# A change to a kernel

A Trainium2 kernel in raw Bass. Each change is traced through the code before it is run; then its result is given, and at the end why.

## The inputs

From the reference program:

~~~python
kernel_name = 'mk_conv_preact_d4_conv_nchw8_r2_9cd7cc'
~~~

The reference program's inputs, by name, type and shape:

~~~text
x: float32 [16, 8, 256, 256]
L1_conv_ln_gamma: float32 [128]
L1_conv_ln_beta: float32 [128]
L1_conv_in_proj_w: float32 [512, 128]
L1_conv_conv_w: float32 [256, 1, 4]
L1_conv_conv_b: float32 [256]
L1_conv_x_proj_w: float32 [72, 256]
L1_conv_dt_proj_w: float32 [256, 8]
L1_conv_dt_proj_b: float32 [256]
L1_conv_A_log: float32 [256, 32]
L1_conv_D: float32 [256]
L1_conv_out_proj_w: float32 [128, 256]
L2_conv_weight: float32 [8, 8, 3, 3]
L2_conv_bias: float32 [8]
L3_conv_weight: float32 [8, 8, 3, 3]
L3_conv_bias: float32 [8]
~~~

## The kernel

This version passes the check below. Parts that the changes do not touch are left out, as marked.

~~~python
from contextlib import ExitStack
import concourse.bass as bass
from concourse import mybir
F32 = mybir.dt.float32
BF16 = mybir.dt.bfloat16
ALU = mybir.AluOpType
ACT = mybir.ActivationFunctionType
P = 128
B, C, H, W = 16, 8, 256, 256
R = 4
TH, TW = H // R, W // R
L = TH * TW
BAND = H // (P // C)
NB = H // BAND
BANDS = BAND // R
T = 512
NC = L // T
TROWS = T // TW
CB = T // W
DI = 256
NH = DI // P
S = 32
DTR = 8
TAPS = 4
PAD = TAPS - 1
XR = 2 * S + DTR
ER = 2 * 3 * C
BORDER = -2.0
EPS = 1e-5
RING = 2
AHEAD = 4
C_GROUP, C_RING = 2, 4
A_RING = 3
LAG = 3
GS = 5
LOG_EXP = "natural_log_exp_and_others"
CENTER, VAR, OUT = 0, 1, 5
X_AT, Z_AT = ((4, 6, 7, 8), (9, 10, 11, 12)), ((13,), (14,))
XPROJ, DT_AT = (17, 18), ((20,), (22,))
SKIP, GATE, STORE_X2 = 2, 3, OUT + 1
SCALE, LAYER_NORM, BASE = VAR - 1, VAR + 2, 8
SILU, SPLIT_REST, SPLIT_MID, SPLIT_LO, STORE_C = 15, 18, 20, 20, 19
SPLUS_IN, SOFTPLUS, SUM_DT, DT_X, NEXT_G1 = (21, 22), 23, (23, 25), (26, 28), 30
PLACES = ((15, 16, 19, 21), (23, 24, 25, 26), (28, 30, S + 2, S + 2))
CONV_AT = {}
# ... lines 46 to 49 left out
MEAN_AT = {"joint": (0, 23), "z1": (3, 29), "x1": (6, 24)}
VAR_AT = {"joint": (0, 26), "z1": (4, 0), "x1": (6, 26)}
DIL_SLOTS = (6, 8, 10, 12, 14, 16, 19)
PADDED_AT = ((0, 29), (4, 4))
LOAD_Z = (0, STORE_X2 + 1)
# ... lines 55 to 57 left out
NORMS = {"raw_first": (RAW, RAW + 1), "x1_first": (X1, X1 + 1), "joint": (RAW, Z0 + 1), "z1": (Z1, Z1 + 1),
         "x1": (X1, X1 + 1), "z0_last": (Z0, Z0 + 1), "z1_last": (Z1, Z1 + 1)}
def tensor_extras(c, s):
    at_state = {("center", c): [CENTER], ("var", c): [VAR], ("out", c): [OUT, OUT], ("xproj", c): XPROJ}
    for half in range(NH):
        at_state["x", c, half] = X_AT[half]
        at_state["z", c, half] = Z_AT[half]
        at_state["dt", c, half] = DT_AT[half]
    work = [(part, use) for use, states in at_state.items() for part, at in enumerate(states) if at == s]
    for (n, k), states in CONV_AT.items():
        work += [(part, ("conv", n, k)) for part, at in enumerate(states) if at == c * S + s]
    for name in MEAN_AT:
        if MEAN_AT[name] == (c, s):
            work.append((0, ("gn_mean", name)))
        if VAR_AT[name] == (c, s):
            work.append((0, ("gn_var", name)))
    return work
def n_parts(use):
    return {"x": TAPS, "conv": 4, "conv_last": 4, "out": NH, "out_last": NH, "xproj": NH}.get(use[0], 1)
def bank_of(use):
    return 0 if use[0] in ("center", "var", "x", "z", "xproj", "dt") else 1
FIRST_USES = [("gn_mean", "raw_first"), ("gn_var", "raw_first"), ("gn_mean", "x1_first"), ("gn_var", "x1_first"),
              ("center", -1), ("var", -1), ("x", -1, 0), ("x", -1, 1), ("z", -1, 0), ("z", -1, 1), ("xproj", -1),
              ("dt", -1, 0), ("dt", -1, 1)]
BODY_USES = [use for c in range(NC) for s in range(S) for part, use in tensor_extras(c, s)
             if part == n_parts(use) - 1]
LAST_USES = ([("out_last", 0), ("gn_mean", "z0_last"), ("gn_var", "z0_last")] + [("conv_last", 0, k) for k in range(NC)]
             + [("gn_mean", "z1_last"), ("gn_var", "z1_last")] + [("conv_last", 1, k) for k in range(NC)])
BY_BANK = [[[use for use in uses if bank_of(use) == bank] for uses in (FIRST_USES, BODY_USES, LAST_USES)]
           for bank in range(2)]
def build(nc, x, scan_w, conv_w, const, out):
    x1_dram = nc.dram_tensor("x1_dram", (C, TH, R, R, TW), F32, kind="Internal").ap()
    x2_dram = nc.dram_tensor("x2_dram", (TH, P, TW), F32, kind="Internal").ap()
    c_dram = nc.dram_tensor("c_dram", (2, S, T), F32, kind="Internal").ap()
    with ExitStack() as ctx:
        def sb(name, shape, dt=F32):
            return ctx.enter_context(nc.sbuf_tensor(name, shape, dt))
        def ps(name, shape):
            return ctx.enter_context(nc.psum_tensor(name, shape, F32))
        def sem(name):
            return ctx.enter_context(nc.semaphore(name))
        center_m = sb("center_m", [P, P])
        mean_m = sb("mean_m", [P, P])
        ident = sb("ident", [P, P])
        group_m = sb("group_m", [P, P])
        group_z = sb("group_z", [P, P])
        halo_keep = sb("halo_keep", [P, 4])
        select = sb("select", [3 * S, S * P], BF16)
        w_x = sb("w_x", [P, TAPS, DI])
        w_z = sb("w_z", [P, DI])
        w_xp = sb("w_xp", [P, NH, XR])
        w_dt = sb("w_dt", [2 * S + DTR, DI])
        w_out = sb("w_out", [P, NH, P])
        conv_bias = sb("conv_bias", [P, NH])
        dt_bias = sb("dt_bias", [P, NH])
        d_skip = sb("d_skip", [P, NH])
        a_neg = sb("a_neg", [P, NH * S])
# ... lines 115 to 122 left out
        x1 = sb("x1", [P, L])
# ... lines 124 to 139 left out
        cen = sb("cen", [P, T])
        sq = sb("sq", [P, T])
        rstd = sb("rstd", [P, T])
        xz = sb("xz", [P, 2, NH, T])
        xc = sb("xc", [P, 2, NH, T])
        zs = sb("zs", [P, 2, NH, T])
        dt = sb("dt", [P, 2, NH, T])
        dtx = sb("dtx", [P, 2, NH, T])
        rest = sq[0:S, :]
        parts = sb("parts", [S, 3, T], BF16)
        c_rows = dt_rows = cen
        b_parts = sb("b_parts", [3 * S, 2, T], BF16)
        u_in = sb("u_in", [P, RING, NH, T])
        h = sb("h", [P, RING, NH, T])
        hc = sb("hc", [P, RING, NH, T])
        c_sb = sb("c_sb", [P, C_RING, C_GROUP, T])
        carry = sb("carry", [P, NH, S])
        proj_ps = ps("proj_ps", [P, T])
        side_ps = ps("side_ps", [P, T])
        b_ps = ps("b_ps", [P, T])
        a_ps = ps("a_ps", [P, A_RING, T])
        y_ps = ps("y_ps", [P, NH, T])
        weights_in = sem("weights_in")
# ... lines 163 to 165 left out
        setup_a = sem("setup_a")
# ... lines 167 to 192 left out
        lo_done = sem("part_lo")
        parts_in = sem("parts_moved")
        exp_done = sem("dt_exp")
        ln_done = sem("dt_ln")
        dt_done = sem("dt_done")
        dtx_done = sem("dtx_done")
        b_cast = sem("b_broadcast")
        c_stored = sem("c_rows_stored")
        c_in = [sem(f"c_group_in{r}") for r in range(C_RING)]
        u_made = sem("state_input")
        a_made = sem("decay")
        h_done = sem("h_done")
        kept = sem("carry_kept")
        hc_done = sem("hc_done")
        summed = sem("y_summed")
        skip_done = sem("y_plus_skip")
        gated = sem("y_gated")
        block = ctx.enter_context(nc.Block())
        def used(b, *use):
            first, body, last = BY_BANK[bank_of(use)]
            if use in first:
                return first.index(use) + 1
            if use in last:
                return len(first) + B * len(body) + last.index(use) + 1
            return b * len(body) + len(first) + body.index(use) + 1
        def read(b, *use):
            return used(b, *use) + 1
        def norm_number(b, name):
            if name in ("raw_first", "x1_first"):
                return ("raw_first", "x1_first").index(name)
            if name in ("z0_last", "z1_last"):
                return 2 + 3 * B + ("z0_last", "z1_last").index(name)
            return b * 3 + 2 + ("joint", "z1", "x1").index(name)
        def chunk(b, c, n=1):
            return (b * NC + (c + 1)) * n
        def state(b, c, s, n=1):
            return (b * (NC * S) + (c * S + s + 1 + AHEAD)) * n
        def start_ahead(engine, *semaphores, n=1):
            for semaphore in semaphores:
                engine.sem_inc(semaphore, AHEAD * n)
        def kept_state(b, c, s):
            return b * ((NC - 1) * S) + (c * S + s + 1)
        def behind(c, s, n):
            at = c * S + s - n
            return at // S, at % S
        def a_slot(s_at, half):
            n = s_at * NH + half
            return n % A_RING if n < UNITS - UNITS % A_RING else n - (UNITS - UNITS % A_RING)
        def a_free(b, c, s, half):
            n = (c * S + s) * NH + half
            slot, at = a_slot(c * S + s, half), n - 1
            while a_slot(at % UNITS // NH, at % NH) != slot:
                at -= 1
            return b * UNITS + at + 1 + AHEAD * NH
        def c_loads(b, c, k):
            return ((b * NC + c) * GROUPS + k) // C_RING * 16 + 16
        N_WEIGHTS = 33
        UNITS, GROUPS = NC * S * NH, S // C_GROUP
        SETUP_V = 4 + TAPS + 2 * (9 + 6)
        SETUP_P = 8
        DIL_AT = [4 + 6 * (k + 1) + 1 + (k == BANDS - 1) for k in range(BANDS)]
        DIL = DIL_AT[-1]
        @block.sync
        def _(sp):
            def load(dst, src):
                sp.dma_start(dst, src).then_inc(weights_in, 16)
# ... lines 259 to 282 left out
            for n in range(2):
# ... lines 284 to 286 left out
                load(w_edge[n][ER:ER + 1, :], conv_w[f"bias{n}"])
            sp.dma_start(x1[0:3 * S, :], const["select"]).then_inc(select_in, 16)
            def load_raw(image):
                img = x[bass.ds(image, 1)].rearrange("o c (g r) w -> (o c g) (r w)", r=BAND)
                sp.dma_start(raw[:, 1:BAND + 1, :], img).then_inc(raw_in, 16)
                sp.dma_start(raw[1:P, 0:1, :], img[0:P - 1, (BAND - 1) * W:]).then_inc(raw_in, 16)
                sp.dma_start(raw[0:P - 1, BAND + 1:, :], img[1:P, 0:W]).then_inc(raw_in, 16)
            def store_x1_rows(number, k):
                sp.wait_ge(dil, number * DIL + DIL_AT[k])
                sp.dma_start(x1_dram.rearrange("c (g l) r q w -> l (c g) r (q w)", l=BANDS)[k],
                             vmax[:, :, 0:W]).then_inc(x1_rows_out, 16)
            def load_x1(number):
                sp.wait_ge(x1_rows_out, number * (BANDS * 16) + BANDS * 16)
                for ch in range(C):
                    sp.dma_start(x1[ch * R * R:(ch + 1) * R * R, :].rearrange("p (t w) -> p t w", w=TW),
                                 x1_dram[ch].rearrange("t r q w -> (r q) t w")).then_inc(x1_in, 16)
            def move_parts(b, c):
                sp.wait_ge(lo_done, chunk(b, c + 1))
                for k in range(3):
                    if k == 2:
                        sp.wait_ge(c_stored, chunk(b, c + 1, 16))
                    sp.dma_start(b_parts[k * S:(k + 1) * S, (c + 1) % 2, :], parts[:, k, :]).then_inc(parts_in, 16)
            def store_c(b, c):
                sp.wait_ge(hi_done, chunk(b, c + 1))
                sp.dma_start(c_dram[(c + 1) % 2], c_rows[S:2 * S, :]).then_inc(c_stored, 16)
            def load_c(b, c, k):
                if k >= C_RING:
                    sp.wait_ge(hc_done, state(b, c, (k - C_RING) * C_GROUP + C_GROUP - 1))
                rows = c_dram[(c + k // GROUPS) % 2, k % GROUPS * C_GROUP:(k % GROUPS + 1) * C_GROUP, :]
                sp.dma_start(c_sb[:, k % C_RING], rows.partition_broadcast(P)).then_inc(c_in[k % C_RING], 16)
            def store_x2(b, use):
                c = use[1]
                sp.wait_ge(side_emptied, read(b, *use))
                if c == 1:
                    sp.wait_ge(z_in, b * (BANDS * 16) + BANDS * 16)
                at = (c - 1) % NC
                sp.dma_start(x2_dram[at * TROWS:(at + 1) * TROWS].rearrange("t p w -> p t w"),
                             x2[:, (c + 1) % 2].rearrange("p (t w) -> p t w", w=TW)).then_inc(x2_out, 16)
            def load_z(b):
                sp.wait_ge(x2_out, chunk(b, 0, 16) + 16)
                for k in range(BANDS):
                    sp.dma_start(z[k * C * R:(k + 1) * C * R, :].rearrange("p (g w) -> p g w", g=NB),
                                 z_source(k)).then_inc(z_in, 16)
            def z_source(k):
                return x2_dram.rearrange("t p w -> t (p w)").rearrange("(g l) (m v) -> l m g v", l=BANDS, v=W)[k]
            def load_edge(b, n, k, conv="conv"):
                if k < 2:
                    sp.wait_ge(padded_done, b * 2 + n + 1)
                else:
                    sp.wait_ge(side_filled, used(b, conv, n, k - 2))
                for dw in range(3):
                    sp.dma_start(edge[dw * C:(dw + 1) * C, k % 2, :].rearrange("p (g w) -> p g w", w=W),
                                 padded[P - C * R + R - 1:P:R, CB * k:CB * (k + 1), dw:dw + W]).then_inc(edge_in[k % 2], 16)
                    sp.dma_start(edge[(3 + dw) * C:(4 + dw) * C, k % 2, :].rearrange("p (g w) -> p g w", w=W),
                                 padded[0:C * R:R, CB * k + 2:CB * (k + 1) + 2, dw:dw + W]).then_inc(edge_in[k % 2], 16)
            def store_output(b, image, conv="conv"):
                sp.wait_ge(side_emptied, read(b, conv, 1, NC - 1))
                for k in range(BANDS):
                    for r in range(R):
                        rows = raw[k * C * R + r:(k + 1) * C * R:R, 1:BAND + 1, :]
                        sp.dma_start(out_rows(image, k * R + r), rows).then_inc(stored, 16)
            def out_rows(image, r):
                return out[bass.ds(image, 1)].rearrange("o c (g r) w -> r (o c) g w", r=BAND)[r]
# ... lines 350 to 353 left out
            load_raw(0)
            for k in range(BANDS):
                store_x1_rows(0, k)
            sp.wait_ge(setup_a, 2)
            load_x1(0)
            store_c(0, -1)
            move_parts(0, -1)
            for k in range(C_RING):
                load_c(0, 0, k)
            sp.sem_inc(stored, BAND * 16)
            with sp.Fori(0, B) as b:
                image_ahead, image_behind = sp.snap((b + 1) % B), sp.snap((b + (B - 1)) % B)
                for c in range(NC):
                    for s in range(S):
                        if (c, s) == (0, 0):
                            sp.wait_ge(stored, b * (BAND * 16) + BAND * 16)
                            load_raw(image_ahead)
                        if s == STORE_X2:
                            store_x2(b, ("out", c))
                        if (c, s) == LOAD_Z:
                            load_z(b)
                        if s == STORE_C:
                            store_c(b, c)
                        if s == SPLIT_LO:
                            move_parts(b, c)
                        if s % C_GROUP == C_GROUP - 1:
                            load_c(b, c, s // C_GROUP + C_RING)
                        if s == DIL_SLOTS[-1] and 1 <= c <= BANDS:
                            store_x1_rows(b + 1, c - 1)
                        if (c, s) == X1_LOAD:
                            sp.wait_ge(base_done, chunk(b, NC - 1))
                            load_x1(b + 1)
                        for n in range(2):
                            if (c, s) == PADDED_AT[n]:
                                load_edge(b, n, 0)
                                load_edge(b, n, 1)
                            for k in range(2, NC):
# ... lines 391 to 395 left out
            store_x2(B, ("out_last", 0))
            load_z(B)
            for n in range(2):
                for k in range(NC):
                    load_edge(B, n, k, "conv_last")
            store_output(B, B - 1, "conv_last")
            sp.wait_ge(stored, (B + 2) * BAND * 16)
            for r in range(C_RING):
                sp.wait_ge(c_in[r], c_loads(B, 0, r))
        @block.gpsimd
        def _(pool):
            pool.memset(w_edge[0][:, :], 0.0).then_inc(edge_zero, 1)
            pool.memset(w_edge[1][:, :], 0.0).then_inc(edge_zero, 1)
            pool.memset(raw[:, :, :], 0.0).then_inc(setup_p, 1)
            pool.memset(padded[:, :, :], 0.0).then_inc(setup_p, 1)
            pool.memset(edge[:, :, :], 1.0).then_inc(setup_p, 1)
            pool.memset(z[:, :], 0.0).then_inc(setup_p, 1)
            for nothing in (xc[:, 1], zs[:, 1], x2[:, 1, :], hc[:, :, :, :]):
                pool.memset(nothing, 0.0).then_inc(setup_p, 1)
            def scale_tokens(b, c):
                pool.wait_ge(rstd_done, chunk(b, c + 1))
                pool.tensor_tensor(cen[:, :], cen[:, :], rstd[:, :], ALU.mult).then_inc(scaled, 1)
            def make_base(b, c):
                pool.wait_ge(g1_done, chunk(b, c + 1))
                pool.wait_ge(x2_out, chunk(b, c, 16) + 16)
                at = (c + 1) % NC
                pool.tensor_tensor(x2[:, at % 2], x1[:, at * T:(at + 1) * T], g1[:, :], ALU.add).then_inc(base_done, 1)
            def softplus_sum(b, c, half):
                pool.wait_ge(ln_done, chunk(b, c + 1))
                pool.tensor_tensor(dt[:, (c + 1) % 2, half], xz[:, 0, half], xz[:, 1, half],
                                   ALU.add).then_inc(dt_done, 1)
            def dt_times_x(b, c, half):
                pool.wait_ge(dt_done, chunk(b, c + 1, NH) - (NH - 1 - half))
                pool.wait_ge(silu_done, chunk(b, c + 1))
                at = (c + 1) % 2
                pool.tensor_tensor(dtx[:, at, half], dt[:, at, half], xc[:, at, half], ALU.mult).then_inc(dtx_done, 1)
            pool.wait_ge(g1_done, 1)
            pool.tensor_tensor(x2[:, 0], x1[:, 0:T], g1[:, :], ALU.add).then_inc(base_done, 1)
            scale_tokens(0, -1)
            for half in range(NH):
                softplus_sum(0, -1, half)
            for half in range(NH):
                dt_times_x(0, -1, half)
            start_ahead(pool, hc_done)
            with pool.Fori(0, B) as b:
                for c in range(NC):
                    for s in range(S):
                        if s % C_GROUP == 0:
                            k = s // C_GROUP
                            pool.wait_ge(c_in[k % C_RING], c_loads(b, c, k))
                        pool.wait_ge(h_done, state(b, c, s, NH))
                        pool.wait_ge(summed, state(b, *behind(c, s, RING)))
                        pool.tensor_tensor(hc[:, s % RING], h[:, s % RING],
                                           c_sb[:, s // C_GROUP % C_RING, s % C_GROUP:s % C_GROUP + 1, :].broadcast_to([P, NH, T]),
                                           ALU.mult).then_inc(hc_done, 1)
                        if s == SCALE:
                            scale_tokens(b, c)
                        if s == BASE:
                            make_base(b, c)
                        for half in range(NH):
                            if s == SUM_DT[half]:
                                softplus_sum(b, c, half)
                            if s == DT_X[half]:
                                dt_times_x(b, c, half)
        @block.scalar
        def _(act):
            act.preload_act_table_set(LOG_EXP)
            act.wait_ge(weights_in, N_WEIGHTS * 16)
            act.activation(a_neg[:, :], a_neg[:, :], ACT.Exp).then_inc(setup_a, 1)
            act.wait_ge(select_in, 16)
            act.activation(select[:, :], x1[0:3 * S, :], ACT.Copy).then_inc(setup_a, 1)
            act.wait_ge(setup_v, 1)
            def group_rstd(b, name):
                lo, hi = NORMS[name]
                act.wait_ge(side_filled, used(b, "gn_var", name))
                act.activation(g_log[:, lo:hi], side_ps[:, 0:hi - lo], ACT.Ln, bias=eps_col[:, :]).then_inc(side_emptied, 1)
                act.wait_ge(side_emptied, read(b, "gn_var", name))
                act.activation(g_rstd[:, lo:hi], g_log[:, lo:hi], ACT.Exp, scale=-0.5).then_inc(ga, 1)
            def centered(b, c):
                act.wait_ge(proj_filled, used(b, "center", c))
                act.wait_ge(c_stored, chunk(b, c, 16))
                act.activation(cen[:, :], proj_ps[:, :], ACT.Copy)
                act.activation(sq[:, :], proj_ps[:, :], ACT.Square).then_inc(proj_emptied, 1)
            def token_rstd(b, c):
                act.wait_ge(proj_filled, used(b, "var", c))
                act.activation(rstd[:, :], proj_ps[:, :], ACT.Ln, bias=eps_col[:, :]).then_inc(proj_emptied, 1)
                act.wait_ge(proj_emptied, read(b, "var", c))
                act.activation(rstd[:, :], rstd[:, :], ACT.Exp, scale=-0.5).then_inc(rstd_done, 1)
            def layer_norm(b, c):
                if (c + 1) % NC:
                    act.activation(u_ln[:, 0:PAD], u_ln[:, T:T + PAD], ACT.Copy).then_inc(carry_u, 1)
                else:
                    act.memzero(u_ln[:, 0:PAD]).then_inc(carry_u, 1)
                act.wait_ge(carry_u, chunk(b, c + 1))
                act.wait_ge(scaled, chunk(b, c + 1))
                act.activation(u_ln[:, PAD:], cen[:, :], ACT.Identity, bias=beta[:, :],
                               scale=gamma[:, :]).then_inc(u_done, 1)
            def copy_x(b, c, half):
                act.wait_ge(proj_filled, used(b, "x", c, half))
                act.activation(xz[:, 0, half], proj_ps[:, :], ACT.Identity,
                               bias=conv_bias[:, half:half + 1]).then_inc(proj_emptied, 1)
            def copy_z(b, c, half):
                act.wait_ge(proj_filled, used(b, "z", c, half))
                act.activation(xz[:, 1, half], proj_ps[:, :], ACT.Copy).then_inc(proj_emptied, 1)
            def silus(b, c):
                act.wait_ge(proj_emptied, read(b, "z", c, NH - 1))
                act.activation(xc[:, (c + 1) % 2], xz[:, 0], ACT.Silu)
                act.activation(zs[:, (c + 1) % 2], xz[:, 1], ACT.Silu).then_inc(silu_done, 1)
                act.preload_act_table_set(LOG_EXP)
            def split_hi(b, c):
                act.wait_ge(proj_filled, used(b, "xproj", c))
                act.activation(dt_rows[2 * S:XR, :], proj_ps[2 * S:XR, :], ACT.Copy)
                act.activation(c_rows[S:2 * S, :], proj_ps[S:2 * S, :], ACT.Copy)
                act.activation(parts[:, 0, :], proj_ps[0:S, :], ACT.Copy).then_inc(hi_done, 1)
            def split_mid(b, c):
                act.wait_ge(proj_emptied, read(b, "xproj", c))
                act.activation(parts[:, 1, :], rest[:, :], ACT.Copy).then_inc(mid_done, 1)
            def softplus_in(b, c, half):
                act.wait_ge(proj_filled, used(b, "dt", c, half))
                act.activation(xz[:, 0, half], proj_ps[:, :], ACT.Abs, bias=dt_bias[:, half:half + 1])
                act.activation(xz[:, 1, half], proj_ps[:, :], ACT.Relu,
                               bias=dt_bias[:, half:half + 1]).then_inc(proj_emptied, 1)
            def softplus_log(b, c):
                act.wait_ge(proj_emptied, read(b, "dt", c, NH - 1))
                act.activation(xz[:, 0], xz[:, 0], ACT.Exp, scale=-1.0).then_inc(exp_done, 1)
                act.wait_ge(exp_done, chunk(b, c + 1))
                act.activation(xz[:, 0], xz[:, 0], ACT.Ln, bias=1.0).then_inc(ln_done, 1)
            def make_decay(b, c, s):
                if s == 0:
                    act.wait_ge(dt_done, chunk(b, c, NH))
                for half in range(NH):
                    act.wait_ge(h_done, a_free(b, c, s, half))
                    at = half * S + s
                    act.activation(a_ps[:, a_slot(c * S + s, half)], dt[:, c % 2, half], ACT.Exp,
                                   scale=a_neg[:, at:at + 1]).then_inc(a_made, 1)
            def keep(b, c, s):
                act.wait_ge(h_done, state(b, c, s, NH))
                act.activation(carry[:, :, s:s + 1], h[:, s % RING, :, T - 1:T], ACT.Copy).then_inc(kept, 1)
            group_rstd(0, "raw_first")
            group_rstd(0, "x1_first")
# ... lines 536 to 584 left out
        def _(pe):
            pe.wait_ge(weights_in, N_WEIGHTS * 16)
            pe.wait_ge(setup_v, SETUP_V)
            pe.wait_ge(setup_a, 2)
            pe.wait_ge(setup_p, SETUP_P)
            def take_scratch(b, *use):
                pe.wait_ge(proj_emptied if bank_of(use) == 0 else side_emptied, used(b, *use))
            def group_product(b, name, rhs):
                lo, hi = NORMS[name]
                for n in range(lo, hi):
                    mm = pe.matmul(side_ps[:, n - lo:n - lo + 1], (group_z if n in (Z0, Z1) else group_m)[:, :],
                                   rhs(n), start=True, stop=True, skip_group_check=True)
                mm.then_inc(side_filled, 1)
            def group_mean(b, name):
                pe.wait_ge(gs, norm_number(b, name) * GS + 1)
                take_scratch(b, "gn_mean", name)
                group_product(b, name, lambda n: mv[:, n, 0:1])
            def group_var(b, name):
                pe.wait_ge(gs, norm_number(b, name) * GS + 4)
                take_scratch(b, "gn_var", name)
                group_product(b, name, lambda n: g_var[:, n:n + 1])
            def center(b, c):
                pe.wait_ge(g1_done, chunk(b, c + 1))
                take_scratch(b, "center", c)
                pe.matmul(proj_ps[:, :], center_m[:, :], g1[:, :], start=True, stop=True).then_inc(proj_filled, 1)
            def variance(b, c):
                take_scratch(b, "var", c)
                pe.matmul(proj_ps[:, :], mean_m[:, :], sq[:, :], start=True, stop=True).then_inc(proj_filled, 1)
            def project_x(b, c, half, tap):
                if tap == 0:
                    pe.wait_ge(u_done, chunk(b, c + 1))
                    take_scratch(b, "x", c, half)
                mm = pe.matmul(proj_ps[:, :], w_x[:, tap, half * P:(half + 1) * P], u_ln[:, tap:tap + T],
                               start=(tap == 0), stop=(tap == TAPS - 1), skip_group_check=True)
                if tap == TAPS - 1:
                    mm.then_inc(proj_filled, 1)
            def project_z(b, c, half):
                take_scratch(b, "z", c, half)
                pe.matmul(proj_ps[:, :], w_z[:, half * P:(half + 1) * P], u_ln[:, PAD:],
                          start=True, stop=True).then_inc(proj_filled, 1)
            def x_proj(b, c, half):
                if half == 0:
                    pe.wait_ge(silu_done, chunk(b, c + 1))
                    take_scratch(b, "xproj", c)
                mm = pe.matmul(proj_ps[0:XR, :], w_xp[:, half, :], xc[:, (c + 1) % 2, half],
                               start=(half == 0), stop=(half == NH - 1), skip_group_check=True)
                if half == NH - 1:
                    mm.then_inc(proj_filled, 1)
            def dt_proj(b, c, half):
                pe.wait_ge(hi_done, chunk(b, c + 1))
                take_scratch(b, "dt", c, half)
                pe.matmul(proj_ps[:, :], w_dt[2 * S:XR, half * P:(half + 1) * P], dt_rows[2 * S:XR, :],
                          start=True, stop=True).then_inc(proj_filled, 1)
            def out_proj(b, use, half):
                c = use[1]
                if half == 0:
                    pe.wait_ge(gated, chunk(b, c))
                    take_scratch(b, *use)
                mm = pe.matmul(side_ps[:, :], w_out[:, half, :], xc[:, (c + 1) % 2, half],
                               start=(half == 0), stop=(half == NH - 1), skip_group_check=True)
                if half == NH - 1:
                    mm.then_inc(side_filled, 1)
            def sum_states(b, c, s):
                pe.wait_ge(hc_done, state(b, c, s))
                for half in range(NH):
                    if s == 0:
                        pe.wait_ge(skip_done, chunk(b, c, NH) - (NH - 1 - half))
                    mm = pe.matmul(y_ps[:, half], ident[:, :], hc[:, s % RING, half],
                                   start=(s == 0), stop=(s == S - 1), skip_group_check=True)
                mm.then_inc(summed, 1)
            def convolve(b, use, part):
# ... lines 656 to 663 left out
                else:
                    pe.wait_ge(edge_in[k % 2], b * (NC * 6 * 16) + ((n * NC + k) // 2 + 1) * (6 * 16))
                    pe.matmul(side_ps[:, :], w_edge[n][:, :], edge[0:ER + 1, k % 2, :],
                              start=False, stop=True, skip_group_check=True).then_inc(side_filled, 1)
            def extra(b, part, use):
                name, *at = use
                if name in ("conv", "conv_last"):
                    convolve(b, use, part)
                elif name in ("out", "out_last"):
                    out_proj(b, use, part)
                elif name == "x":
                    project_x(b, *at, part)
                elif name == "xproj":
                    x_proj(b, *at, part)
                else:
                    {"center": center, "var": variance, "z": project_z, "dt": dt_proj,
                     "gn_mean": group_mean, "gn_var": group_var}[name](b, *at)
# ... lines 681 to 683 left out
            for use in FIRST_USES:
                for part in range(n_parts(use)):
                    extra(0, part, use)
            start_ahead(pe, b_cast)
            pe.sem_inc(summed, AHEAD - LAG)
            with pe.Fori(0, B) as b:
                for c in range(NC):
                    pe.wait_ge(parts_in, chunk(b, c, 3 * 16))
                    for s in range(S):
                        sel = select[:, s * P:(s + 1) * P]
                        pe.wait_ge(u_made, state(b, *behind(c, s, 1)))
                        pe.matmul(b_ps[:, :], sel, b_parts[:, c % 2, :], start=True, stop=True).then_inc(b_cast, 1)
                        sum_states(b, *behind(c, s, LAG))
                        for part, use in tensor_extras(c, s):
                            extra(b, part, use)
            for s in range(LAG):
                sum_states(B, *behind(0, s, LAG))
            for use in LAST_USES:
                for part in range(n_parts(use)):
                    extra(B, part, use)
        @block.vector
        def _(dve):
            steps = 0
            def own(ins):
                nonlocal steps
                steps += 1
                ins.then_inc(setup_v, 1)
                dve.wait_ge(setup_v, steps)
            own(dve.memset(eps_col[:, :], EPS))
            dve.wait_ge(weights_in, N_WEIGHTS * 16)
            dve.wait_ge(setup_a, 1)
            own(dve.tensor_scalar(a_neg[:, :], a_neg[:, :], -1.0, None, ALU.mult))
            for k in reversed(range(TAPS)):
# ... lines 717 to 719 left out
            for n in range(2):
                for dw in range(3):
                    for kh in range(3):
# ... lines 723 to 729 left out
                        if kh:
                            own(dve.tensor_tensor(w_main[n][:, dw, :], w_main[n][:, dw, :], cen[:, 0:P], ALU.add))
            def partition_stats(kind, k, src):
                return dve.bn_stats(stats[:, kind, k, :], src)
            def raw_stats(k):
                return partition_stats(RAW, k, raw[:, 1 + 2 * k:3 + 2 * k, :].rearrange("p a w -> p (a w)"))
            def z_stats(kind, k):
                return partition_stats(kind, k, z[:, k * T:(k + 1) * T])
            def x1_stats(k):
                return partition_stats(X1, k, x1[:, k * T:(k + 1) * T])
            def group_local(b, name):
                lo, hi = NORMS[name]
                dve.wait_ge(st, norm_number(b, name) + 1)
                dve.memset(spare[:, :], 0.0)
                for n in range(lo, hi):
                    last = dve.bn_aggr(mv[:, n, :], stats[:, n, :, :])
                last.then_inc(gs, 1)
            def group_deviation(b, name):
                lo, hi = NORMS[name]
                at = norm_number(b, name) * GS
                dve.wait_ge(side_filled, used(b, "gn_mean", name))
                dve.tensor_copy(g_mean[:, lo:hi], side_ps[:, 0:hi - lo]).then_inc(side_emptied, 1)
                dve.wait_ge(side_emptied, read(b, "gn_mean", name))
                dve.tensor_tensor(g_dev[:, lo:hi], mv[:, lo:hi, 0], g_mean[:, lo:hi], ALU.subtract).then_inc(gs, 1)
                dve.wait_ge(gs, at + 2)
                dve.tensor_tensor(g_dev[:, lo:hi], g_dev[:, lo:hi], g_dev[:, lo:hi], ALU.mult).then_inc(gs, 1)
                dve.wait_ge(gs, at + 3)
                dve.tensor_tensor(g_var[:, lo:hi], g_dev[:, lo:hi], mv[:, lo:hi, 1], ALU.add).then_inc(gs, 1)
            def group_shift(b, name):
                lo, hi = NORMS[name]
                dve.wait_ge(ga, norm_number(b, name) + 1)
                dve.scalar_tensor_tensor(out=g_shift[:, lo:hi], in0=g_mean[:, lo:hi], scalar=-1.0,
                                         in1=g_rstd[:, lo:hi], op0=ALU.mult, op1=ALU.mult).then_inc(gs, 1)
                dve.wait_ge(gs, norm_number(b, name) * GS + 5)
            def normed(kind, dst, src):
                return dve.tensor_scalar(dst, src, g_rstd[:, kind:kind + 1], g_shift[:, kind:kind + 1],
                                         ALU.mult, ALU.add)
            def scale_step(number, at, ins):
                ins.then_inc(dil, 1)
                dve.wait_ge(dil, number * DIL + at)
            def halo_scales(number):
                for side in range(2):
                    keep, fill = halo_keep[:, 2 * side:2 * side + 1], halo_keep[:, 2 * side + 1:2 * side + 2]
                    scale_step(number, 1 + 2 * side,
                               dve.tensor_scalar(halo[:, 2 * side:2 * side + 1], keep, g_rstd[:, RAW:RAW + 1], None,
                                                    ALU.mult))
                    scale_step(number, 2 + 2 * side,
                               dve.scalar_tensor_tensor(out=halo[:, 2 * side + 1:2 * side + 2], in0=keep,
                                                           scalar=g_shift[:, RAW:RAW + 1], in1=fill,
                                                           op0=ALU.mult, op1=ALU.add))
# ... lines 780 to 812 left out
            def make_g1(b, c):
                at = (c + 2) % NC
                dve.wait_ge(proj_filled, used(b, "center", c))
                dve.wait_ge(base_done, chunk(b, c + 1))
                normed(X1, g1[:, :], x1[:, at * T:(at + 1) * T]).then_inc(g1_done, 1)
            def pad(b, n):
                normed(Z0 + n, padded[:, 1:NB + 1, 1:W + 1].rearrange("p g (w q) -> p g q w", q=R),
                       z[:, :].rearrange("p (g q w) -> p g q w", g=NB, q=R)).then_inc(padded_done, 1)
            def add_conv(b, use):
                _, n, k = use
                dve.wait_ge(side_filled, used(b, *use))
                block_z = z[:, k * T:(k + 1) * T].rearrange("p (g q w) -> p g q w", g=CB, q=R)
                block_o = raw[:, 1 + CB * k:1 + CB * (k + 1), :].rearrange("p g (w q) -> p g q w", q=R)
                dve.tensor_tensor(block_o if n else block_z, side_ps[:, :].rearrange("p (g w q) -> p g q w", g=CB, q=R),
                                  block_z, ALU.add).then_inc(side_emptied, 1)
            def conv_stats(b, use):
                k = use[2]
                dve.wait_ge(side_emptied, read(b, *use))
                last = z_stats(Z1, k)
                if k == NC - 1:
                    last.then_inc(st, 1)
            def make_u(b, c, s):
                if s == 0:
                    dve.wait_ge(dtx_done, chunk(b, c, NH))
                dve.wait_ge(b_cast, state(b, c, s))
                dve.wait_ge(h_done, state(b, *behind(c, s, RING), NH))
                dve.tensor_tensor(u_in[:, s % RING], dtx[:, c % 2],
                                  b_ps[:, :].unsqueeze(1).broadcast_to([P, NH, T]), ALU.mult).then_inc(u_made, 1)
            def scan(b, c, s, half):
                r = s % RING
                if half == 0:
                    dve.wait_ge(hc_done, state(b, *behind(c, s, RING)))
                    if (c or s >= RING) and (c < NC - 1 or s < RING):
                        dve.wait_ge(kept, kept_state(b, *behind(c, s, RING)))
                    dve.wait_ge(u_made, state(b, c, s))
                dve.wait_ge(a_made, state(b, c, s, NH) - (NH - 1 - half))
                start = carry[:, half, s:s + 1] if c else 0.0
                dve.tensor_tensor_scan(h[:, r, half], a_ps[:, a_slot(c * S + s, half)], u_in[:, r, half], start,
                                       ALU.mult, ALU.add).then_inc(h_done, 1)
            def split_rest(b, c):
                dve.wait_ge(hi_done, chunk(b, c + 1))
                dve.tensor_tensor(rest[:, :], proj_ps[0:S, :], parts[:, 0, :], ALU.subtract).then_inc(proj_emptied, 1)
            def split_lo(b, c):
                dve.wait_ge(mid_done, chunk(b, c + 1))
                dve.tensor_tensor(parts[:, 2, :], rest[:, :], parts[:, 1, :], ALU.subtract).then_inc(lo_done, 1)
            def add_skip(b, c):
                for half in range(NH):
                    dve.wait_ge(summed, state(b, *behind(c, 0, 1)))
                    dve.scalar_tensor_tensor(out=xc[:, (c + 1) % 2, half], in0=xc[:, (c + 1) % 2, half],
                                             scalar=d_skip[:, half:half + 1], in1=y_ps[:, half],
                                             op0=ALU.mult, op1=ALU.add).then_inc(skip_done, 1)
            def gate(b, c):
                dve.wait_ge(skip_done, chunk(b, c, NH))
                dve.tensor_tensor(xc[:, (c + 1) % 2], xc[:, (c + 1) % 2], zs[:, (c + 1) % 2],
                                  ALU.mult).then_inc(gated, 1)
            def residual(b, use):
                c = use[1]
                dve.wait_ge(side_filled, used(b, *use))
                dve.tensor_tensor(x2[:, (c + 1) % 2], x2[:, (c + 1) % 2], side_ps[:, :],
                                  ALU.add).then_inc(side_emptied, 1)
# ... lines 873 to 890 left out
            group_deviation(0, "x1_first")
            group_shift(0, "x1_first")
            normed(X1, g1[:, :], x1[:, 0:T]).then_inc(g1_done, 1)
            make_g1(0, -1)
            split_rest(0, -1)
            split_lo(0, -1)
            start_ahead(dve, u_made)
            start_ahead(dve, h_done, n=NH)
            with dve.Fori(0, B) as b:
                make_u(b, 0, 0)
                for c in range(NC):
                    for s in range(S):
                        scan(b, c, s, 0)
                        if s == SKIP:
                            add_skip(b, c)
                        if s + 1 < S or c + 1 < NC:
                            make_u(b, *behind(c, s, -1))
                        scan(b, c, s, 1)
                        if s == GATE:
                            gate(b, c)
                        if s == OUT:
                            residual(b, ("out", c))
                        if s == SPLIT_REST:
                            split_rest(b, c)
                        if s == SPLIT_LO:
# ... lines 916 to 971 left out
def tables():
# ... lines 973 to 976 left out
    select = np.tile(np.kron(np.eye(S), np.ones((1, P))), (3, 1))
# ... lines 978 to 980 left out
    row = np.arange(P) // (C * R) * R + np.arange(P) % R
# ... lines 982 to 987 left out
def kernel(x, L1_conv_ln_gamma, L1_conv_ln_beta, L1_conv_in_proj_w, L1_conv_conv_w, L1_conv_conv_b,
# ... lines 989 to 993 left out
    def column(a):
        return np.asarray(a).reshape(-1, 1)
# ... lines 996 to 1005 left out
    for n, (w, bias) in enumerate(((L2_conv_weight, L2_conv_bias), (L3_conv_weight, L3_conv_bias))):
        w = np.asarray(w)
        by_tap = w.transpose(1, 2, 3, 0).reshape(C, 9 * C)
        convs[f"main{n}"] = np.tile(np.repeat(by_tap, R, axis=0), (BANDS, 1))
        convs[f"above{n}"] = w[:, :, 0, :].transpose(2, 1, 0).reshape(3 * C, C)
        convs[f"below{n}"] = w[:, :, 2, :].transpose(2, 1, 0).reshape(3 * C, C)
        convs[f"bias{n}"] = np.tile(np.repeat(np.asarray(bias), R), BANDS).reshape(1, P)
    nc = bacc.Bacc("TRN2", target_bir_lowering=False, num_devices=1)
    arrays = {}
    def give(name, a):
        a = np.ascontiguousarray(a)
        arrays[name] = a
        return nc.dram_tensor(name, a.shape, mybir.dt.from_np(a.dtype), kind="ExternalInput").ap()
# ... lines 1019 to 1022 left out
    out = nc.dram_tensor("out", (B, C, H, W), F32, kind="ExternalOutput").ap()
# ... lines 1024 to 1026 left out
~~~

## The check

Each version is built for the chip and then run in the instruction-level simulator with its race detector on. The run must end, and the outputs must be finite and agree with the reference within bounds. A version can fail by a data race, a semaphore race, a deadlock, NaN or inf, wrong values, a read of memory that it has not written, or a refusal by the build. The simulator fills memory that was never written with NaN and refuses most reads of bytes that still belong to an earlier tile.

## Change 1, to the kernel above

~~~diff
--- before.py
+++ after.py
@@ -29,8 +29,14 @@
 EPS = 1e-5
 RING = 2
 AHEAD = 4
-C_GROUP, C_RING = 2, 4
+C_GROUP, C_RING = 1, 4
 A_RING = 3
+U_RING = 4
+B_RING = 2
+POOL_U = [s for s in range(S) if (13 * s + 20) % S < 12]
+DVE_U = [s for s in range(S) if s not in POOL_U]
+ND, NP = len(DVE_U), len(POOL_U)
+U_AHEAD = sum(s < U_RING for s in POOL_U)
 LAG = 3
 GS = 5
 LOG_EXP = "natural_log_exp_and_others"
@@ -88,7 +94,7 @@
 def build(nc, x, scan_w, conv_w, const, out):
     x1_dram = nc.dram_tensor("x1_dram", (C, TH, R, R, TW), F32, kind="Internal").ap()
     x2_dram = nc.dram_tensor("x2_dram", (TH, P, TW), F32, kind="Internal").ap()
-    c_dram = nc.dram_tensor("c_dram", (2, S, T), F32, kind="Internal").ap()
+    bc_dram = nc.dram_tensor("bc_dram", (2, 2 * S, T), F32, kind="Internal").ap()
     with ExitStack() as ctx:
         def sb(name, shape, dt=F32):
             return ctx.enter_context(nc.sbuf_tensor(name, shape, dt))
@@ -102,7 +108,7 @@
         group_m = sb("group_m", [P, P])
         group_z = sb("group_z", [P, P])
         halo_keep = sb("halo_keep", [P, 4])
-        select = sb("select", [3 * S, S * P], BF16)
+        select = sb("select", [3 * S, ND * P], BF16)
         w_x = sb("w_x", [P, TAPS, DI])
         w_z = sb("w_z", [P, DI])
         w_xp = sb("w_xp", [P, NH, XR])
@@ -147,9 +153,10 @@
         dtx = sb("dtx", [P, 2, NH, T])
         rest = sq[0:S, :]
         parts = sb("parts", [S, 3, T], BF16)
-        c_rows = dt_rows = cen
+        bc_rows = dt_rows = cen
         b_parts = sb("b_parts", [3 * S, 2, T], BF16)
-        u_in = sb("u_in", [P, RING, NH, T])
+        u_in = sb("u_in", [P, U_RING, NH, T])
+        b_sb = sb("b_sb", [P, B_RING, T])
         h = sb("h", [P, RING, NH, T])
         hc = sb("hc", [P, RING, NH, T])
         c_sb = sb("c_sb", [P, C_RING, C_GROUP, T])
@@ -199,7 +206,9 @@
         b_cast = sem("b_broadcast")
         c_stored = sem("c_rows_stored")
         c_in = [sem(f"c_group_in{r}") for r in range(C_RING)]
-        u_made = sem("state_input")
+        u_made = sem("state_input_by_vector")
+        pu_made = sem("state_input_by_pool")
+        b_in = [sem(f"b_row_in{r}") for r in range(B_RING)]
         a_made = sem("decay")
         h_done = sem("h_done")
         kept = sem("carry_kept")
@@ -230,6 +239,14 @@
         def start_ahead(engine, *semaphores, n=1):
             for semaphore in semaphores:
                 engine.sem_inc(semaphore, AHEAD * n)
+        def made_by_vector(b, c, s):
+            return (b * NC + c) * ND + DVE_U.index(s) + 1 + AHEAD
+        def made_by_pool(b, j):
+            return b * (NC * NP) + j + 1 + AHEAD
+        def pool_index(c, s):
+            return c * NP + POOL_U.index(s)
+        def b_loads(b, j):
+            return (b * (NC * NP) + j) // B_RING * 16 + 16
         def kept_state(b, c, s):
             return b * ((NC - 1) * S) + (c * S + s + 1)
         def behind(c, s, n):
@@ -308,12 +325,19 @@
                     sp.dma_start(b_parts[k * S:(k + 1) * S, (c + 1) % 2, :], parts[:, k, :]).then_inc(parts_in, 16)
             def store_c(b, c):
                 sp.wait_ge(hi_done, chunk(b, c + 1))
-                sp.dma_start(c_dram[(c + 1) % 2], c_rows[S:2 * S, :]).then_inc(c_stored, 16)
+                sp.dma_start(bc_dram[(c + 1) % 2], bc_rows[0:2 * S, :]).then_inc(c_stored, 16)
             def load_c(b, c, k):
                 if k >= C_RING:
                     sp.wait_ge(hc_done, state(b, c, (k - C_RING) * C_GROUP + C_GROUP - 1))
-                rows = c_dram[(c + k // GROUPS) % 2, k % GROUPS * C_GROUP:(k % GROUPS + 1) * C_GROUP, :]
+                first = S + k % GROUPS * C_GROUP
+                rows = bc_dram[(c + k // GROUPS) % 2, first:first + C_GROUP, :]
                 sp.dma_start(c_sb[:, k % C_RING], rows.partition_broadcast(P)).then_inc(c_in[k % C_RING], 16)
+            def load_b(b, j):
+                if j >= B_RING:
+                    sp.wait_ge(pu_made, made_by_pool(b, j - B_RING))
+                row = POOL_U[j % NP]
+                sp.dma_start(b_sb[:, j % B_RING, :],
+                             bc_dram[j // NP % 2, row:row + 1, :].partition_broadcast(P)).then_inc(b_in[j % B_RING], 16)
             def store_x2(b, use):
                 c = use[1]
                 sp.wait_ge(side_emptied, read(b, *use))
@@ -360,6 +384,8 @@
             move_parts(0, -1)
             for k in range(C_RING):
                 load_c(0, 0, k)
+            for j in range(B_RING + U_AHEAD):
+                load_b(0, j)
             sp.sem_inc(stored, BAND * 16)
             with sp.Fori(0, B) as b:
                 image_ahead, image_behind = sp.snap((b + 1) % B), sp.snap((b + (B - 1)) % B)
@@ -378,6 +404,8 @@
                             move_parts(b, c)
                         if s % C_GROUP == C_GROUP - 1:
                             load_c(b, c, s // C_GROUP + C_RING)
+                        if (s + U_RING) % S in POOL_U:
+                            load_b(b, pool_index(*behind(c, s, -U_RING)) + B_RING)
                         if s == DIL_SLOTS[-1] and 1 <= c <= BANDS:
                             store_x1_rows(b + 1, c - 1)
                         if (c, s) == X1_LOAD:
@@ -402,6 +430,8 @@
             sp.wait_ge(stored, (B + 2) * BAND * 16)
             for r in range(C_RING):
                 sp.wait_ge(c_in[r], c_loads(B, 0, r))
+            for j in range(U_AHEAD, U_AHEAD + B_RING):
+                sp.wait_ge(b_in[j % B_RING], b_loads(B, j))
         @block.gpsimd
         def _(pool):
             pool.memset(w_edge[0][:, :], 0.0).then_inc(edge_zero, 1)
@@ -429,6 +459,16 @@
                 pool.wait_ge(silu_done, chunk(b, c + 1))
                 at = (c + 1) % 2
                 pool.tensor_tensor(dtx[:, at, half], dt[:, at, half], xc[:, at, half], ALU.mult).then_inc(dtx_done, 1)
+            def make_u(b, c, s):
+                j = pool_index(c, s)
+                if s == POOL_U[0]:
+                    pool.wait_ge(dtx_done, chunk(b, c, NH))
+                pool.wait_ge(b_in[j % B_RING], b_loads(b, j))
+                if c or s >= U_RING:
+                    pool.wait_ge(h_done, state(b, *behind(c, s, U_RING), NH))
+                pool.tensor_tensor(u_in[:, s % U_RING], dtx[:, c % 2],
+                                   b_sb[:, j % B_RING:j % B_RING + 1, :].broadcast_to([P, NH, T]),
+                                   ALU.mult).then_inc(pu_made, 1)
             pool.wait_ge(g1_done, 1)
             pool.tensor_tensor(x2[:, 0], x1[:, 0:T], g1[:, :], ALU.add).then_inc(base_done, 1)
             scale_tokens(0, -1)
@@ -436,7 +476,10 @@
                 softplus_sum(0, -1, half)
             for half in range(NH):
                 dt_times_x(0, -1, half)
-            start_ahead(pool, hc_done)
+            start_ahead(pool, hc_done, pu_made)
+            for s in range(U_RING):
+                if s in POOL_U:
+                    make_u(0, 0, s)
             with pool.Fori(0, B) as b:
                 for c in range(NC):
                     for s in range(S):
@@ -457,13 +500,17 @@
                                 softplus_sum(b, c, half)
                             if s == DT_X[half]:
                                 dt_times_x(b, c, half)
+                        if (s + U_RING) % S in POOL_U:
+                            make_u(b, *behind(c, s, -U_RING))
         @block.scalar
         def _(act):
             act.preload_act_table_set(LOG_EXP)
             act.wait_ge(weights_in, N_WEIGHTS * 16)
             act.activation(a_neg[:, :], a_neg[:, :], ACT.Exp).then_inc(setup_a, 1)
             act.wait_ge(select_in, 16)
-            act.activation(select[:, :], x1[0:3 * S, :], ACT.Copy).then_inc(setup_a, 1)
+            for k, s in enumerate(DVE_U):
+                made = act.activation(select[:, k * P:(k + 1) * P], x1[0:3 * S, s * P:(s + 1) * P], ACT.Copy)
+            made.then_inc(setup_a, 1)
             act.wait_ge(setup_v, 1)
             def group_rstd(b, name):
                 lo, hi = NORMS[name]
@@ -505,7 +552,7 @@
             def split_hi(b, c):
                 act.wait_ge(proj_filled, used(b, "xproj", c))
                 act.activation(dt_rows[2 * S:XR, :], proj_ps[2 * S:XR, :], ACT.Copy)
-                act.activation(c_rows[S:2 * S, :], proj_ps[S:2 * S, :], ACT.Copy)
+                act.activation(bc_rows[0:2 * S, :], proj_ps[0:2 * S, :], ACT.Copy)
                 act.activation(parts[:, 0, :], proj_ps[0:S, :], ACT.Copy).then_inc(hi_done, 1)
             def split_mid(b, c):
                 act.wait_ge(proj_emptied, read(b, "xproj", c))
@@ -690,9 +737,11 @@
                 for c in range(NC):
                     pe.wait_ge(parts_in, chunk(b, c, 3 * 16))
                     for s in range(S):
-                        sel = select[:, s * P:(s + 1) * P]
-                        pe.wait_ge(u_made, state(b, *behind(c, s, 1)))
-                        pe.matmul(b_ps[:, :], sel, b_parts[:, c % 2, :], start=True, stop=True).then_inc(b_cast, 1)
+                        if s in DVE_U:
+                            k = DVE_U.index(s)
+                            pe.wait_ge(u_made, made_by_vector(b, c, s) - 1)
+                            pe.matmul(b_ps[:, :], select[:, k * P:(k + 1) * P], b_parts[:, c % 2, :],
+                                      start=True, stop=True).then_inc(b_cast, 1)
                         sum_states(b, *behind(c, s, LAG))
                         for part, use in tensor_extras(c, s):
                             extra(b, part, use)
@@ -832,11 +881,12 @@
                 if k == NC - 1:
                     last.then_inc(st, 1)
             def make_u(b, c, s):
-                if s == 0:
+                if s == DVE_U[0]:
                     dve.wait_ge(dtx_done, chunk(b, c, NH))
-                dve.wait_ge(b_cast, state(b, c, s))
-                dve.wait_ge(h_done, state(b, *behind(c, s, RING), NH))
-                dve.tensor_tensor(u_in[:, s % RING], dtx[:, c % 2],
+                dve.wait_ge(b_cast, made_by_vector(b, c, s))
+                if c or s >= U_RING:
+                    dve.wait_ge(h_done, state(b, *behind(c, s, U_RING), NH))
+                dve.tensor_tensor(u_in[:, s % U_RING], dtx[:, c % 2],
                                   b_ps[:, :].unsqueeze(1).broadcast_to([P, NH, T]), ALU.mult).then_inc(u_made, 1)
             def scan(b, c, s, half):
                 r = s % RING
@@ -844,10 +894,13 @@
                     dve.wait_ge(hc_done, state(b, *behind(c, s, RING)))
                     if (c or s >= RING) and (c < NC - 1 or s < RING):
                         dve.wait_ge(kept, kept_state(b, *behind(c, s, RING)))
-                    dve.wait_ge(u_made, state(b, c, s))
+                    if s in DVE_U:
+                        dve.wait_ge(u_made, made_by_vector(b, c, s))
+                    else:
+                        dve.wait_ge(pu_made, made_by_pool(b, pool_index(c, s)))
                 dve.wait_ge(a_made, state(b, c, s, NH) - (NH - 1 - half))
                 start = carry[:, half, s:s + 1] if c else 0.0
-                dve.tensor_tensor_scan(h[:, r, half], a_ps[:, a_slot(c * S + s, half)], u_in[:, r, half], start,
+                dve.tensor_tensor_scan(h[:, r, half], a_ps[:, a_slot(c * S + s, half)], u_in[:, s % U_RING, half], start,
                                        ALU.mult, ALU.add).then_inc(h_done, 1)
             def split_rest(b, c):
                 dve.wait_ge(hi_done, chunk(b, c + 1))
@@ -897,13 +950,14 @@
             start_ahead(dve, u_made)
             start_ahead(dve, h_done, n=NH)
             with dve.Fori(0, B) as b:
-                make_u(b, 0, 0)
+                if 0 in DVE_U:
+                    make_u(b, 0, 0)
                 for c in range(NC):
                     for s in range(S):
                         scan(b, c, s, 0)
                         if s == SKIP:
                             add_skip(b, c)
-                        if s + 1 < S or c + 1 < NC:
+                        if (s + 1 < S or c + 1 < NC) and (s + 1) % S in DVE_U:
                             make_u(b, *behind(c, s, -1))
                         scan(b, c, s, 1)
                         if s == GATE:
~~~

### Trace

1. Hunks in order.
 - Constants: `C_GROUP` 2→1, plus `U_RING = 4`, `B_RING = 2`, `POOL_U`, `DVE_U`, `ND`, `NP`, `U_AHEAD`.
 - `c_dram`→`bc_dram` (2, 64, 512). `select` narrows to `ND * P`, and `bc_rows` aliases `cen`.
 - `u_in` gets 4 slots; new `b_sb` has 2. New semaphores are `pu_made` and `b_in[2]`.
 - Counting helpers are added for the two makers and the B loads.
 - SP: `store_c` stores 64 rows, `load_c` is re-indexed, `load_b` is new in prologue and body, and the tail waits on `b_in`.
 - Pool: `make_u` in prologue and body, and a head start on `pu_made`.
 - ACT: `select` is built in 20 pieces; `split_hi` copies rows 0:64.
 - PE: the b matmul runs only for `DVE_U`. DVE: `make_u` and `scan` use new counts and slots.

2. Sets. (13s+20)%32 < 12 gives `POOL_U` = 1,4,6,9,11,14,16,19,21,26,28,31. So NP=12, ND=20 and U_AHEAD=1. NC=8, so NC*NP=96, which is even and keeps `j % B_RING` consistent across images. 0 is in `DVE_U`, so `make_u(b, 0, 0)` on DVE is kept.

3. Vector/PE counts.
 - First trip: PE waits `u_made` ≥ 4 (head start 4), then raises `b_cast` 4→5. DVE waits 5 and makes `u_made` 5.
 - For s=2, PE waits 5, the read of state 0.
 - At c=1, s=0: 20+0+1+4=25, and 20 products plus 4 precede it.
 - `b_ps` is therefore never overwritten before its reader finishes.

4. Pool counts.
 - `pu_made` starts at 4. The prologue makes (0,0,1), the only pool state below 4, giving 5. `scan(0,0,1)` waits `made_by_pool(0,0)` = 5.
 - Middle: pool slot (0,0) makes state 4, j=1, value 6, which is what its scan waits for.
 - Wrap: pool slot (7,29) makes `pool_index(8,1)` = 96, value b*96+101. The next image's scan asks (b+1)*96+5, the same.

5. Can SP hang in the prologue? `load_b(0,2)` waits `pu_made` ≥ 5. Pool needs `b_in[0]` from `load_b(0,0)`, already issued, and `dtx_done` ≥ 2 from its own prologue. That chain goes through ACT, PE and DVE prologues, whose SP inputs (such as `load_x1`) precede this wait. It progresses.

6. B loads in the body.
 - At SP (0,0), (0+4) is in `POOL_U`, so j = 1+2 = 3 waits `made_by_pool(b,1)`, made by pool at its own slot (0,0). It needs b_in for j=1, issued earlier.
 - In general SP at slot s waits for pool at slot s, the level the `hc_done` wait in `load_c` already imposes.
 - Each `b_in` slot has one load in flight, since load j waits product j-2 and that product waited the full 16. This respects the skill's DMA page on sharing a semaphore between flights.
 - Tail: after b=15 the loads reach `b_loads(16,1)` for slot 1 and `b_loads(16,2)` for slot 0. The tail loops j=1,2, which matches.

7. Does a load read `bc_dram` before its store?
 - Next-chunk B rows are first requested at s+4=28, index 10, j=12: SP slot 24. C rows of the next chunk come at k=32, slot 28.
 - SP passes `sp.wait_ge(c_stored, chunk(b, c + 1, 16))` in `move_parts` at slot 20, so both follow a landed store. The prologue has the same order.

8. Does `store_c(b,c)` overwrite rows still being read?
 - It writes `bc_dram[(c+1)%2]` at slot 19. Chunk c-1's last loads are B at (c-1,22) and C at (c-1,27).
 - SP at (c,18) waited `hc_done` of state 18. By then pool had passed the `b_in` and `c_in` waits of all those loads. Ordered.

9. Fewer C rows ahead: is there a hang?
 - SP at slot s has issued C rows through s+3. Its printed waits at s are `side_emptied` at 6 (DVE slot 5), `hi_done` at 19 and `lo_done` at 20 (DVE slot 20, needing `hc_done` 18).
 - Pool slot 8 needs `x2_out` from SP slot 6, reached after hc 5.
 - Lines 391–395 (further edge loads and output stores) and ACT's slot order are left out; nothing printed needs four states beyond s.

10. `u_in` reuse.
 - Pool writes slot s%4 after `h_done` of s-4 for both halves. At (7,29) it waits (7,29), which pool already held.
 - DVE `make_u(b,0,0)` has no `h_done` wait for b≥1. Is the read by scan (7,28) finished? `scan(7,31)` waited `hc_done` of (7,29), which pool raised only after `h_done` (7,29). It is finished.
 - States 2 and 3: `scan(0,1)` waits `hc_done` of the previous (7,31), which covers slots 2 and 3.
 - State 1 by pool follows its `h_done` (7,29) wait.

11. DVE lost the `h_done` wait two states behind. `h` overwrite remains guarded by `hc_done` at RING and by `kept`; in the scans `u_made` or `pu_made` guards `u_in`.

12. `dtx` reuse. Pool writes `dtx[(c+1)%2]` at 26 and 28. Its readers are chunk c-1 products on DVE (last state 30) and on pool itself; `h_done` (c,26) covers the DVE ones. New pool reads at (c,29) wait `dtx_done` for both halves, and partitions match core by core.

13. `cen` rows 0:32, newly written by `split_hi`. Their former reader is `layer_norm` on ACT. ACT then waits `proj_filled` for xproj, which through PE's `u_done` follows that read. The DMA read of 0:64 is closed by `act.wait_ge(c_stored, ...)` in `centered`. PE's dt rows are 64:72, untouched.

14. Shapes and legality.
 - `b_sb[:, j%2, :]` is [128,512] while the source is probably [128,1,512]. Is that refused? `load_raw` already copies [127,256] into [127,1,256], so a unit-dimension difference is accepted.
 - Pool operands are all SBUF with partition start 0. ACT reads PSUM rows 0:64 from start 0.
 - `select` pieces end at column 20*128; x1 reads end at 31*128 (state 30), inside 4096. `setup_a` still reaches 2, on the last piece of a FIFO engine.

15. Space: select -3072, u_in +8192, b_sb +4096, c_sb -8192 gives +1024 bytes. Some allocations are left out, so no total can be formed; the growth is small.

16. `c_in` now climbs to (16*256)//4*16+16 = 16400, from 8208. A semaphore's ceiling is left open here, and no printed line breaks.

17. Weighing: no fault was found. The riskiest new access is pool's write of `u_in` beside DVE's scans, closed by `pool.wait_ge(h_done, state(b, *behind(c, s, U_RING), NH))`. The remainder is SP's shorter C lead against unseen waits, and space. A pass is forecast.

Verdict before the run: it passes the check (chance of passing: 83 in 100).

### Result

The version passed the check. It also gave the right result on a Trainium2 chip.

## Why change 1 passed

A near version deadlocked:

~~~text
DeadlockException: Deadlock detected!
simulate(): machine quiescent with 18 timeline(s) still parked — deadlock:
  Core 0: PL waits for SP, SP waits for PL.
  The program has branches, so an instruction said to be still to come may never run.
  Core 0: PL is stuck at I-2219 (EventSemaphore, just before kernel.py:469): b_row_in0 (Sem146) is 16 and must be >= 32. SP I-175 (DMACopy, kernel.py:338) would add 16, but SP is stuck at it; 47 more instructions would add to it.
[cut]
~~~

From that version to this one:

~~~diff
--- before.py
+++ after.py
@@ -37,4 +37,5 @@
 DVE_U = [s for s in range(S) if s not in POOL_U]
 ND, NP = len(DVE_U), len(POOL_U)
+U_AHEAD = sum(s < U_RING for s in POOL_U)
 LAG = 3
 GS = 5
@@ -384,5 +385,5 @@
             for k in range(C_RING):
                 load_c(0, 0, k)
-            for j in range(B_RING):
+            for j in range(B_RING + U_AHEAD):
                 load_b(0, j)
             sp.sem_inc(stored, BAND * 16)
@@ -430,6 +431,5 @@
             for r in range(C_RING):
                 sp.wait_ge(c_in[r], c_loads(B, 0, r))
-            ahead = sum(s < U_RING for s in POOL_U)
-            for j in range(ahead, ahead + B_RING):
+            for j in range(U_AHEAD, U_AHEAD + B_RING):
                 sp.wait_ge(b_in[j % B_RING], b_loads(B, j))
         @block.gpsimd
~~~

The place easiest to break is the B-row load sequence between SP's prologue and its loop. In the loop SP loads `pool_index(...) + B_RING` at each slot whose state four ahead is in `POOL_U`. At slot 0 that is state 4, index 1, so load 3. The prologue must therefore issue loads 0, 1 and 2. `for j in range(B_RING + U_AHEAD)` does so: `B_RING` is 2 and `U_AHEAD` is 1, because pool makes only state 1 before its loop.

The near version ran `for j in range(B_RING)` and skipped load 2. Load 3 still went through, since pool made state 4 from load 1. At slot 2 pool makes state 6, index 2, and needs `b_in[0]` ≥ 32. Only load 0 had reached that slot, so the value was 16. SP's next load into it is load 4, which waits for `made_by_pool(b, 2)` = 7, the product pool could not make. The message shows this: `b_row_in0` is 16, must be ≥ 32, and SP's DMACopy that would add 16 is itself stuck. That this DMACopy is load 4 is likely; the message gives no index.

The rule is from the code: prologue loads must reach the loop's first index, and a load may wait only for a product whose own row is already issued.

The trace in hindsight. The forecast was right. Steps 5 and 6 decided it: step 5 has `load_b(0,2)` waiting for `pu_made` ≥ 5, which pool reaches from load 0, and step 6 starts the loop at j = 3, so no index is skipped. The closing step named the `u_in` write as the riskiest access rather than this count, though both were closed.

Step 9's list of SP's printed waits is incomplete: it leaves out, among others, `stored` at (0, 0), `x2_out` in `load_z`, `z_in` in `store_x2`, `dil` in `store_x1_rows` at slot 19, `base_done` at `X1_LOAD` and `padded_done` in `load_edge`. Its conclusion held in the run. Step 9 also rested partly on left-out SP and ACT lines. Step 14 took its unit-dimension comparison from `raw`, whose allocation is left out, and step 15 could form no full space total. Step 16 left the height of `c_in`, 16400, open. The pass, in the simulator and on the chip, settles these four doubts for this kernel.

To carry over. When a load ring gains a consumer that runs ahead in a prologue, list the load indices from the prologue and from the loop's first trips, and check that they join without a gap and that no load waits for a product needing a later load.
